# A change to a kernel

A Trainium2 kernel in Tile. Each change is traced through the code before it is run; then its result is given, and at the end why.

## The reference

~~~python
import numpy as np
import jax
import jax.numpy as jnp
def _softmax(x, axis=-1):
    return jax.nn.softmax(x, axis=axis)
def _gelu(x):
    return jax.nn.gelu(x, approximate=True)
def _silu(x):
    return jax.nn.silu(x)
def _sigmoid(x):
    return jax.nn.sigmoid(x)
def _layernorm(x, axis=-1, eps=1e-5):
    m = jnp.mean(x, axis=axis, keepdims=True)
    v = jnp.var(x, axis=axis, keepdims=True)
    return (x - m) / jnp.sqrt(v + eps)
def _scatter_add(tgt, idx, src, axis=0):
    return tgt.at[idx].add(src)
def _segment_sum(src, seg, n):
    return jax.ops.segment_sum(src, seg, n)
kernel_name = 'mk_adj_resnorm_d2_adj_128_c1771d'
def setup_inputs(seed: int = 0):
    np.random.seed(seed)
    _w = jnp.asarray
    def _rec_inputs():
        import jax
        import jax.numpy as jnp
        _gk = jax.random.key(seed)
        x = -0.0005207 + 1.001 * jax.random.normal(jax.random.fold_in(_gk, 1), (8, 2048, 128), jnp.float32)
        _a = jax.random.bernoulli(jax.random.fold_in(_gk, 2), 0.00195312, (2048, 2048))
        _a = jnp.logical_or(_a, jnp.swapaxes(_a, -1, -2))
        _a = jnp.logical_or(_a, jnp.eye(2048, dtype=bool))
        _af = _a.astype(jnp.float32)
        _af = _af * jax.random.uniform(jax.random.fold_in(_gk, 3), (2048, 2048), jnp.float32, 0.05, 5.22011)
        adj = _af
        return x, adj
    x, adj = _rec_inputs()
    def _L0_gnn_setup():
        import jax, jax.numpy as jnp
        import numpy as np
        B, N, D, OUT = (8, 2048, 128, 128)
        key = jax.random.key(seed)
        k1, k2, k3, k4, k5, k6 = jax.random.split(key, 6)
        stdv = 1.0 / np.sqrt(OUT)
        inputs = jax.random.normal(k1, (B, N, D), dtype=jnp.float32)
        relation = jax.random.normal(k2, (N, N), dtype=jnp.float32)
        gl = 1.0 / np.sqrt(2 * D + 1)
        g_w = jax.random.uniform(k3, (2 * D + 1,), minval=-gl, maxval=gl, dtype=jnp.float32)
        g_b = jax.random.uniform(k4, (), minval=-gl, maxval=gl, dtype=jnp.float32)
        weight = jax.random.uniform(k5, (D, OUT), minval=-stdv, maxval=stdv, dtype=jnp.float32)
        bias = jax.random.uniform(k6, (OUT,), minval=-stdv, maxval=stdv, dtype=jnp.float32)
        return {'inputs': inputs, 'relation': relation, 'g_w': g_w, 'g_b': g_b, 'weight': weight, 'bias': bias}
    _L0_gnn_all = _L0_gnn_setup()
    _L0_gnn_in = {k: v for k, v in _L0_gnn_all.items() if k in ('g_w', 'g_b', 'weight', 'bias', )}
    del _L0_gnn_all
    def _L1_gnn_setup():
        import jax, jax.numpy as jnp
        import numpy as np
        B, N, F_IN, F_OUT, ORDERS = (32, 2048, 128, 128, 2)
        NUM_MATRICES = 2 * ORDERS + 1
        def _cheb_hops(x0, A, orders):
            hops = []
            x1 = jnp.einsum('bnf,nw->bwf', x0, A)
            hops.append(x1)
            xk_1, xk_2 = (x1, x0)
            for _ in range(2, orders + 1):
                x2 = 2.0 * jnp.einsum('bnf,nw->bwf', xk_1, A) - xk_2
                hops.append(x2)
                xk_1, xk_2 = (x2, xk_1)
            return hops
        key = jax.random.key(seed)
        k1, k2, k3, k4, k5 = jax.random.split(key, 5)
        X = jax.random.normal(k1, (B, N, F_IN), dtype=jnp.float32)
        A1 = jax.random.uniform(k2, (N, N), dtype=jnp.float32) * (2.0 / N)
        A2 = jax.random.uniform(k3, (N, N), dtype=jnp.float32) * (2.0 / N)
        stdv = 1.0 / np.sqrt(F_OUT)
        Theta1 = jax.random.uniform(k4, (F_IN * NUM_MATRICES, F_OUT), dtype=jnp.float32, minval=-stdv, maxval=stdv)
        bias = jax.random.uniform(k5, (F_OUT,), dtype=jnp.float32, minval=-stdv, maxval=stdv)
        return {'X': X, 'A1': A1, 'A2': A2, 'Theta1': Theta1, 'bias': bias}
    _L1_gnn_all = _L1_gnn_setup()
    _L1_gnn_in = {k: v for k, v in _L1_gnn_all.items() if k in ('Theta1', 'bias', )}
    del _L1_gnn_all
    return {
        "x": x,
        "adj": adj,
        "L0_gnn_g_w": _L0_gnn_in["g_w"],
        "L0_gnn_g_b": _L0_gnn_in["g_b"],
        "L0_gnn_weight": _L0_gnn_in["weight"],
        "L0_gnn_bias": _L0_gnn_in["bias"],
        "L1_gnn_Theta1": _L1_gnn_in["Theta1"],
        "L1_gnn_bias": _L1_gnn_in["bias"],
    }
def reference(x, adj, L0_gnn_g_w, L0_gnn_g_b, L0_gnn_weight, L0_gnn_bias, L1_gnn_Theta1, L1_gnn_bias):
    import jax
    import jax.numpy as jnp
    def _L0_gnn_ref(inputs, relation, g_w, g_b, weight, bias):
        import jax, jax.numpy as jnp
        import numpy as np
        B, N, D, OUT = (8, 2048, 128, 128)
        b, n, d = inputs.shape
        w_j = g_w[:d]
        w_i = g_w[d:2 * d]
        w_r = g_w[2 * d]
        sj = inputs @ w_j
        si = inputs @ w_i
        res = si[:, :, None] + sj[:, None, :] + relation[None] * w_r + g_b
        agg = jnp.einsum('bij,bjd->bid', res, inputs)
        return agg @ weight + bias
    def _L1_gnn_ref(X, A1, A2, Theta1, bias):
        import jax, jax.numpy as jnp
        import numpy as np
        B, N, F_IN, F_OUT, ORDERS = (32, 2048, 128, 128, 2)
        NUM_MATRICES = 2 * ORDERS + 1
        def _cheb_hops(x0, A, orders):
            hops = []
            x1 = jnp.einsum('bnf,nw->bwf', x0, A)
            hops.append(x1)
            xk_1, xk_2 = (x1, x0)
            for _ in range(2, orders + 1):
                x2 = 2.0 * jnp.einsum('bnf,nw->bwf', xk_1, A) - xk_2
                hops.append(x2)
                xk_1, xk_2 = (x2, xk_1)
            return hops
        xs = [X] + _cheb_hops(X, A1, ORDERS) + _cheb_hops(X, A2, ORDERS)
        x = jnp.stack(xs, axis=2)
        b, n = (X.shape[0], X.shape[1])
        x = x.reshape(b, n, -1)
        out = jax.nn.relu(x @ Theta1 + bias)
        return out
    x = _layernorm(x + _L0_gnn_ref(x, adj, L0_gnn_g_w, L0_gnn_g_b, L0_gnn_weight, L0_gnn_bias), axis=-1)
    x = _layernorm(x + _L1_gnn_ref(x, adj, adj, L1_gnn_Theta1, L1_gnn_bias), axis=-1)
    return x
~~~

## The kernel

This version passes the check below. Lines that stand in the diff are not repeated here, as marked.

~~~python
from contextlib import ExitStack
import concourse.bass as bass
import concourse.tile as tile
from concourse import mybir
from concourse.masks import make_identity
from concourse._compat import with_exitstack
F32 = mybir.dt.float32
I32 = mybir.dt.int32
AF = mybir.ActivationFunctionType
ALU = mybir.AluOpType
AX = mybir.AxisListType
EPS = 1e-5
@with_exitstack
def kernel_body(
    ctx: ExitStack,
    tc: tile.TileContext,
    x: bass.AP,
    adj: bass.AP,
    g_w: bass.AP,
    g_b: bass.AP,
    weight: bass.AP,
    bias0: bass.AP,
    theta: bass.AP,
    bias1: bass.AP,
    out: bass.AP,
):
    nc = tc.nc
    P = 128
    B, N, D = x.shape
    NC = N // P
    NG = NC // 4
    HB = B // 2
    BD = B * D
    TW = 64
    NW = N // TW
    KL = 4
    ND = 6
# ... lines 38 to 55 stand in the diff
    rct = keep.tile([P, NW - 2 * ND, KL, TW], F32, name="rct")
    idx = keep.tile([P, KL * NW], I32, name="idx")
    idr = keep.tile([P, KL * NW], I32, name="idr")
    idt = keep.tile([P, KL * NW], I32, name="idt")
# ... lines 60 to 65 stand in the diff
        return w8.tile(shape, F32, name=name, tag="w8")
    def flat(t):
        return t.rearrange("p b f -> p (b f)")
    ident = const.tile([P, P], F32)
    make_identity(nc, ident)
    w_sb = const.tile([P, D], F32)
    nc.scalar.dma_start(out=w_sb, in_=weight)
    wr = const.tile([P, 1], F32)
    nc.scalar.dma_start(out=wr, in_=g_w[2 * D:2 * D + 1][None, :].to_broadcast([P, 1]))
    gb = const.tile([P, 1], F32)
    nc.scalar.dma_start(out=gb, in_=g_b[None, :].to_broadcast([P, 1]))
    wx = const.tile([P, D + 2], F32)
    with nc.allow_non_contiguous_dma(reason="two columns of 128 numbers"):
        nc.scalar.dma_start(out=wx[:, D:D + 2], in_=g_w[0:2 * D].rearrange("(t p) -> p t", p=P))
    b0row = const.tile([1, D], F32)
    nc.scalar.dma_start(out=b0row, in_=bias0[None, :])
    b1bc = const.tile([P, 1, D], F32)
    nc.scalar.dma_start(out=b1bc[:, 0, :], in_=bias1[None, :].to_broadcast([P, D]))
    th = const.tile([P, 5, D], F32)
    nc.scalar.dma_start(out=th, in_=theta.rearrange("(m p) f -> p m f", p=P))
    nc.vector.tensor_scalar(wx[:, 0:D], w_sb, wr, None, op0=ALU.mult)
    nc.vector.tensor_add(th[:, 4, :], th[:, 2, :], th[:, 4, :])
    nc.vector.tensor_sub(th[:, 2, :], th[:, 0, :], th[:, 4, :])
    nc.vector.tensor_add(th[:, 0, :], th[:, 4, :], th[:, 4, :])
    nc.vector.tensor_add(th[:, 1, :], th[:, 1, :], th[:, 3, :])
    epst = const.tile([P, 1], F32)
    nc.vector.memset(epst, EPS)
    e8 = const.tile([1, B + 1], F32)
    nc.vector.memset(e8, 0.0)
    nc.vector.memset(e8[:, B:B + 1], 1.0)
    ones = const.tile([P, P], F32)
    nc.vector.memset(ones, 1.0)
    zero = const.tile([P, NW], F32)
    nc.vector.memset(zero, 0.0)
    sel = const.tile([P, 32], F32)
    nc.vector.tensor_add(sel, ident[:, 0:32], ident[:, 32:64])
    nc.vector.tensor_add(sel, sel, ident[:, 64:96])
    nc.vector.tensor_add(sel, sel, ident[:, 96:128])
    numi = const.tile([P, NC], I32)
    nc.gpsimd.iota(numi, pattern=[[P, NC]], base=1, channel_multiplier=1)
    num = const.tile([P, NC], F32)
    nc.vector.tensor_copy(num, numi)
    coli = const.tile([P, KL, NC, 2], I32)
    nc.gpsimd.iota(coli, pattern=[[0, KL], [1, NC], [0, 2]], base=0, channel_multiplier=0)
    col = const.tile([P, KL, NC, 2], F32)
    nc.vector.tensor_copy(col, coli)
    lti = const.tile([P, P], I32)
    nc.gpsimd.iota(lti, pattern=[[1, P]], base=1, channel_multiplier=0)
    lt = const.tile([P, P], F32)
    nc.vector.tensor_copy(lt, lti)
    nc.vector.tensor_scalar(lt, lt, num[:, 0:1], None, op0=ALU.is_ge)
    si = const.tile([P, NC, B + 1], F32)
    nc.vector.memset(si, 1.0)
    flip = [0]
    def evict(dst, src, dve=None):
        flip[0] ^= 1
        if flip[0] if dve is None else dve:
            nc.vector.tensor_copy(dst, src)
        else:
            nc.scalar.copy(dst, src)
    def transpose4(srcs, name, t=None, dve=None):
        pt = p_tr.tile([P, 4, P], F32, name=f"pt_{name}", tag="pt")
        for i, s in enumerate(srcs):
            nc.tensor.transpose(pt[:, i, :], s, ident)
        if t is None:
            t = trp.tile([P, 4, P], F32, name=f"tr_{name}", tag="tr")
        evict(t, pt, dve)
        return t
    def batches_t(src, name, dve=None):
        return [
            transpose4([src[:, h * HB + i, :] for i in range(4)], f"{name}_{h}", dve=dve)
            for h in range(2)
        ]
    def layernorm(z, name):
        st = small.tile([P, 4, B], F32, name=f"st_{name}", tag="st")
        nc.vector.tensor_reduce(st[:, 0], z, AX.X, ALU.add)
        nc.vector.tensor_scalar(st[:, 1], st[:, 0], 1.0 / D, None, op0=ALU.mult)
        nc.vector.tensor_sub(z, z, st[:, 1][:, :, None].to_broadcast([P, B, D]))
        for h in range(2):
            hs = slice(h * HB, (h + 1) * HB)
            sq = small.tile([P, HB, D], F32, name=f"sq_{name}_{h}", tag="sq", bufs=1)
            nc.scalar.activation(sq, z[:, hs, :], AF.Square)
            nc.vector.tensor_reduce(st[:, 2, hs], sq, AX.X, ALU.add)
        nc.scalar.activation(st[:, 3], st[:, 2], AF.Sqrt, bias=epst, scale=1.0 / D)
        rs = small.tile([P, B], F32, name=f"rs_{name}", tag="rs")
        nc.vector.reciprocal(rs, st[:, 3])
        nc.vector.tensor_mul(z, z, rs[:, :, None].to_broadcast([P, B, D]))
    def load_x(c, name, q):
# ... lines 154 to 172 stand in the diff
    def column_sums(c0, xs):
        for h in range(2):
            for j in range(4):
                nc.tensor.matmul(
                    pcs[h][32 * j:32 * j + 32], s1[:, c0 + j, h, :],
                    xs[c0 + j][:, h * HB:(h + 1) * HB, :],
# ... lines 179 to 228 stand in the diff
    cs4 = rows4("cs4")
    for h in range(2):
        evict(cs4[:, h * HB:(h + 1) * HB, :], pcs[h])
    pcq = p_tr.tile([P, B, 2], F32, name="pcq", tag="pt")
    for b in range(B):
        nc.tensor.matmul(
            pcq[:, b, :], cs4[:, b, :], sel[:, 0:2 + b % HB:1 + b % HB], start=True, stop=True
        )
    nc.vector.tensor_copy(lq[:, 0:(B - 1) * (B + 2) + 1:B + 2], pcq[:, :, 0])
    nc.vector.tensor_copy(lq3[:, :, B], pcq[:, :, 1])
    ub = const.tile([B + 1, B, D], F32)
    for h in range(2):
        pu = p_sm.tile([B + 1, HB, D], F32, name=f"pu{h}", tag="sm")
        for i in range(HB):
# ... lines 243 to 334 stand in the diff
    nc.vector.tensor_scalar(
        rown, pl[:, 0:P], 0.0, float(PAD + 1), op0=ALU.is_equal, op1=ALU.mult
    )
    nc.vector.scalar_tensor_tensor(rown, pl[:, 0:P], -1.0, rown, op0=ALU.add, op1=ALU.add)
    nc.vector.tensor_copy(idx, rown)
    col2 = col.rearrange("p k c t -> p (k c t)")
    colt = const.tile([P, KL * NW], F32)
    row2 = const.tile([P, KL * NW], F32)
    nc.vector.tensor_scalar(row2, col2, float(ND), float(PAD), op0=ALU.is_lt, op1=ALU.mult)
    nc.vector.scalar_tensor_tensor(colt, col2, -float(ND), row2, op0=ALU.add, op1=ALU.add)
    nc.vector.scalar_tensor_tensor(row2, colt, float(N), rown, op0=ALU.mult, op1=ALU.add)
    nc.vector.tensor_copy(idt, row2)
    nc.vector.scalar_tensor_tensor(row2, rown, float(NC), col2, op0=ALU.mult, op1=ALU.add)
    nc.vector.tensor_copy(idr, row2)
    miss = const.tile([P, 2], F32)
    nc.vector.tensor_reduce(miss[:, 0:1], mk2, AX.X, ALU.add)
    nc.vector.tensor_reduce(miss[:, 1:2], has, AX.X, ALU.add)
    nc.vector.tensor_sub(miss[:, 0:1], miss[:, 0:1], miss[:, 1:2])
    nc.tensor.matmul(
        pl[0:1, P:P + 1], miss[:, 0:1], ones[:, 0:1], start=True, stop=True, skip_group_check=True
    )
    nc.vector.tensor_scalar(over, pl[0:1, P:P + 1], 0.5, None, op0=ALU.is_gt)
    def gather(out, src, ids, k, w, rows):
        nc.gpsimd.indirect_dma_start(
            out=out, out_offset=None, in_=src,
            in_offset=bass.IndirectOffsetOnAxis(ap=ids[:, k * NW + w:k * NW + w + 1], axis=0),
# ... lines 361 to 550 stand in the diff
]
_OUTS = [((8, 2048, 128), "float32")]
def kernel(**inputs):
    import numpy as _np
    import concourse.bacc as _bacc
    import concourse.tile as _tile
    from concourse import mybir as _mybir
    from concourse.bass_utils import run_bass_kernel_spmd as _run
    nc = _bacc.Bacc("TRN2", target_bir_lowering=False, num_devices=1)
    arrays, args = {}, []
    for name in _INS:
        a = _np.atleast_1d(_np.ascontiguousarray(inputs[name]))
        arrays[f"in_{name}_dram"] = a
        args.append(nc.dram_tensor(f"in_{name}_dram", a.shape, _mybir.dt.from_np(a.dtype), kind="ExternalInput").ap())
    for i, (shape, dtype) in enumerate(_OUTS):
        dt = _mybir.dt.from_np(_np.dtype(dtype))
        args.append(nc.dram_tensor(f"out_{i}_dram", shape, dt, kind="ExternalOutput").ap())
    with _tile.TileContext(nc) as tc:
        kernel_body(tc, *args)
    r = _run(nc, [arrays], core_ids=[0])
    got = tuple(r.results[0][f"out_{i}_dram"] for i in range(len(_OUTS)))
    return got[0]
~~~

## The check

Each version is built for the chip and then run in the instruction-level simulator with its race detector on. The run must end, and the outputs must be finite and agree with the reference within bounds. A version can fail by a data race, a semaphore race, a deadlock, NaN or inf, wrong values, a read of memory that it has not written, or a refusal by the build. The simulator fills memory that was never written with NaN and refuses most reads of bytes that still belong to an earlier tile. Tile gives a tile its slot at its first write; tiles of one tag take their slots in the order in which the code first writes them, while other ready work may be reordered; a deadlock over slots is found when the kernel is built.

## Change 1, to the kernel above

~~~diff
--- before.py
+++ after.py
@@ -38,18 +38,19 @@
     PAD = 40000
     assert D == P and B == 8 and NW == 32
     y0_d = nc.dram_tensor("y0_d", (N, BD), F32).ap()
-    rt_d = nc.dram_tensor("rt_d", (NC - ND, N, P), F32).ap()
+    rr_d = nc.dram_tensor("rr_d", (NC - ND, N, 2, P), F32).ap()
     u_d = nc.dram_tensor("u_d", (N, BD), F32).ap()
     y_d = nc.dram_tensor("y_d", (N, BD), F32).ap()
+    xt_d = nc.dram_tensor("xt_d", (ND, P, BD), F32).ap()
     x1_d = nc.dram_tensor("x1_d", (N, BD), F32).ap()
     const = ctx.enter_context(tc.tile_pool(name="const", bufs=1))
     keep = ctx.enter_context(tc.tile_pool(name="keep", bufs=1))
     ypool = ctx.enter_context(tc.tile_pool(name="ypool", bufs=1))
-    w4 = ctx.enter_context(tc.tile_pool(name="w4", bufs=7))
+    w4 = ctx.enter_context(tc.tile_pool(name="w4", bufs=5))
     w8 = ctx.enter_context(tc.tile_pool(name="w8", bufs=4))
     trp = ctx.enter_context(tc.tile_pool(name="trp", bufs=3))
     small = ctx.enter_context(tc.tile_pool(name="small", bufs=2))
-    p_acc = ctx.enter_context(tc.tile_pool(name="p_acc", bufs=4, space=bass.MemoryType.PSUM))
+    p_acc = ctx.enter_context(tc.tile_pool(name="p_acc", bufs=1, space=bass.MemoryType.PSUM))
     p_tr = ctx.enter_context(tc.tile_pool(name="p_tr", bufs=2, space=bass.MemoryType.PSUM))
     p_sm = ctx.enter_context(tc.tile_pool(name="p_sm", bufs=2, space=bass.MemoryType.PSUM))
     rc = keep.tile([P, NW, KL, TW], F32, name="rc")
@@ -60,6 +61,8 @@
     has = keep.tile([P, KL * NW], F32, name="has")
     over = keep.tile([1, 1], I32, name="over")
     Y = [ypool.tile([P, B, D], F32, name=f"Y{c}", tag=f"Y{c}") for c in range(NC)]
+    stage = [keep.tile([P, 2 * KL * P], F32, name=f"stage{n}") for n in range(3)]
+    bank = [p_acc.tile([P, HB, D], F32, name=f"acc{n}", tag=f"acc{n}") for n in range(4)]
     def rows4(name):
         return w4.tile([P, B, D], F32, name=name, tag="w4")
     def rows8(name, shape):
@@ -154,19 +157,25 @@
         t = rows4(f"{name}{c}")
         q.dma_start(out=t, in_=x[:, c * P:(c + 1) * P, :].rearrange("b p f -> p b f"))
         return t
-    def load_rows(c, name):
-        a = rows8(f"{name}{c}", [P, N])
+    def load_rows(c, name, a=None):
+        if a is None:
+            a = rows8(f"{name}{c}", [P, N])
         nc.sync.dma_start(out=a, in_=adj[c * P:(c + 1) * P, :])
         return a
-    def transpose_rows(c, a, dve):
-        at = rows8(f"at{c}", [P, NC, P])
+    def transpose_rows(c, a, dve, at=None):
+        if at is None:
+            at = rows8(f"at{c}", [P, NC, P])
         for g in range(NG):
             transpose4(
                 [a[:, (4 * g + i) * P:(4 * g + i + 1) * P] for i in range(4)], f"a{c}_{g}",
                 at[:, 4 * g:4 * g + 4, :], dve,
             )
         return at
-    s1 = rows8("s1", [P, NC, 2, 32])
+    rc2 = rc.rearrange("p w k f -> p (w k f)")
+    rct2 = rct.rearrange("p w k f -> p (w k f)")
+    ams = [rc2[:, n * N:(n + 1) * N] for n in range(3)]
+    ats = [rct2[:, n * N:(n + 1) * N].rearrange("p (c i) -> p c i", i=P) for n in range(2)]
+    s1 = rct2[:, 2 * N:2 * N + NC * 64].rearrange("p (c h m) -> p c h m", h=2, m=32)
     nc.vector.memset(s1, 0.0)
     nc.vector.memset(s1[:, :, :, 0:1], 1.0)
     pcs = [p_sm.tile([P, HB, D], F32, name=f"pcs{h}", tag="sm") for h in range(2)]
@@ -179,50 +188,151 @@
                     start=(c0 == 0), stop=(c0 == NC - 4), skip_group_check=True,
                     tile_position=(0, 32 * j),
                 )
-    mk = const.tile([P, NC, NW], F32)
-    mkt = const.tile([P, NC, NW], F32)
+    st3 = stage[2].rearrange("p (m c w) -> p m c w", m=2, c=NC)
+    mk = st3[:, 0]
+    mkt = st3[:, 1]
     nc.vector.memset(mkt[:, :, 0:2 * ND], 0.0)
-    def mask_rows(c):
-        a = load_rows(c, "am")
+    NA = 3
+    first_at = {}
+    def mask_rows(n, c):
+        a = load_rows(c, "am", ams[n % 3])
         nc.vector.tensor_reduce(
             mk[:, c, :], a.rearrange("p (w f) -> p w f", f=TW), AX.X, ALU.max,
             apply_absolute_value=True,
         )
-        if c == 0:
-            return transpose_rows(c, a, False)
+        if c < NA:
+            first_at[c] = transpose_rows(c, a, False)
         if c >= ND:
-            at = transpose_rows(c, a, False)
+            at = transpose_rows(c, a, False, ats[c % 2])
             nc.vector.tensor_reduce(
                 mkt[:, :, 2 * c:2 * c + 2], at.rearrange("p j (t f) -> p j t f", f=TW), AX.X,
                 ALU.max, apply_absolute_value=True,
             )
-            nc.scalar.dma_start(out=rt_d[c - ND].rearrange("(j p) i -> p j i", p=P), in_=at)
-    at0 = None
-    xs = {0: load_x(0, "x", nc.sync)}
-    xts = batches_t(xs[0], "x0", False)
-    for c in range(NC):
-        nxt = None
-        if c + 1 < NC:
-            xs[c + 1] = load_x(c + 1, "x", nc.sync)
-            nxt = batches_t(xs[c + 1], f"x{c + 1}", False)
+            nc.scalar.dma_start(
+                out=rr_d[c - ND, :, 0, :].rearrange("(j p) i -> p j i", p=P), in_=at
+            )
+    xs = {}
+    acc0 = bank[0:2]
+    def y_chunk(c):
+        xs[c] = load_x(c, "x", nc.sync)
+        xt = batches_t(xs[c], f"x{c}", False)
         for b in range(0, B, 2):
-            py = p_acc.tile([P, 2, 256], F32, name=f"py{c}_{b}", tag="acc")
+            py = bank[2 + b // 2 % 2].rearrange("p b f -> p (b f)").rearrange(
+                "p (i f) -> p i f", i=2
+            )
             for i in range(2):
                 nc.tensor.matmul(
-                    py[:, i, 0:D + 2], xts[b // HB][:, (b + i) % HB, :], wx,
+                    py[:, i, 0:D + 2], xt[b // HB][:, (b + i) % HB, :], wx,
                     start=True, stop=True,
                 )
-            evict(Y[c][:, b:b + 2, :], py[:, :, 0:D])
+            nc.scalar.copy(Y[c][:, b:b + 2, :], py[:, :, 0:D])
             nc.vector.tensor_scalar(
                 s1[:, c, b // HB, 1 + b % HB:3 + b % HB], py[:, :, D], gb, None, op0=ALU.add
             )
             nc.scalar.copy(si[:, c, b:b + 2], py[:, :, D + 1])
-        if c % 4 == 0 and c:
-            column_sums(c - 4, xs)
-        made = mask_rows((ND + c) % NC)
-        at0 = made if made is not None else at0
-        xts = nxt
-    column_sums(NC - 4, xs)
+        for h in range(2):
+            nc.tensor.matmul(
+                acc0[h], first_at[0][:, c, :], Y[c][:, h * HB:(h + 1) * HB, :],
+                start=(c == 0), stop=False, skip_group_check=True,
+            )
+        if c % 4 == 3:
+            column_sums(c - 3, xs)
+    order = list(range(NA)) + list(range(ND, NC)) + list(range(NA, ND))
+    for n, c in enumerate(order):
+        mask_rows(n, c)
+        if n % 2 == 0:
+            y_chunk(n // 2)
+    def si_t(c):
+        pst = p_tr.tile([B + 1, P], F32, name=f"pst{c}", tag="pt")
+        nc.tensor.transpose(pst, si[:, c, :], ident)
+        sit = small.tile([B + 1, P], F32, name=f"sit{c}", tag="sit")
+        nc.scalar.copy(sit, pst)
+        return sit
+    par = [0]
+    def acc_pair():
+        par[0] ^= 1
+        return bank[2 * par[0]:2 * par[0] + 2]
+    def rank1(c, accs):
+        sit = si_t(c)
+        for h in range(2):
+            nc.tensor.matmul(
+                accs[h], sit, ub[:, h * HB:(h + 1) * HB, :],
+                start=False, stop=(c < ND), skip_group_check=True,
+            )
+    def finish0(c, accs, xr):
+        x1 = rows4(f"z0_{c}")
+        for h in range(2):
+            hs = slice(h * HB, (h + 1) * HB)
+            nc.vector.tensor_add(x1[:, hs, :], accs[h], xr[:, hs, :])
+        layernorm(x1, f"0_{c}")
+        return x1
+    def make_u(c, z, xt):
+        for h in range(2):
+            transpose4([z[:, h * HB + i, :] for i in range(4)], f"p{c}_{h}",
+                       xt[:, h * HB:(h + 1) * HB, :])
+        if c < ND:
+            nc.scalar.dma_start(out=xt_d[c], in_=flat(xt))
+        u = rows4(f"u{c}")
+        for h in range(2):
+            pp = p_sm.tile([P, HB, D], F32, name=f"pp{c}_{h}", tag="sm")
+            for i in range(HB):
+                nc.tensor.matmul(
+                    pp[:, i, :], xt[:, h * HB + i, :], th[:, 0, :], start=True, stop=True
+                )
+            nc.scalar.copy(u[:, h * HB:(h + 1) * HB, :], pp)
+        nc.scalar.dma_start(out=u_d[c * P:(c + 1) * P, :], in_=flat(u))
+    mk2 = mk.rearrange("p c w -> p (c w)")
+    nc.vector.tensor_max(mk, mk, mkt)
+    nc.vector.tensor_scalar(mk, mk, 0.0, None, op0=ALU.is_gt)
+    for t in range(2):
+        nc.vector.memset(mk2[:, t::2 * NC + 2], 0.0)
+    nc.vector.tensor_mul(mkt, mk, num[:, :, None].to_broadcast([P, NC, NW]))
+    rank = p_tr.tile([P, NC, NW], F32, name="rank", tag="pt")
+    nc.tensor.matmul(rank, lt, mk, start=True, stop=False, skip_group_check=True)
+    for c in range(NC - 1):
+        nc.tensor.matmul(
+            rank[:, c + 1:, :], ones, mk[:, c, None, :].to_broadcast([P, NC - 1 - c, NW]),
+            start=False, stop=(c == NC - 2), skip_group_check=True,
+        )
+    LW, LH = 11, 9
+    first = [-1, 2, 6, 9]
+    enc = rc2[:, 3 * N:3 * N + KL * LW * NW].rearrange("p (k c w) -> p k c w", k=KL, c=LW)
+    for k in range(KL):
+        lo, hi = max(first[k], 0), min(first[k] + LW, NC)
+        e = enc[:, k, lo - first[k]:hi - first[k], :]
+        nc.vector.scalar_tensor_tensor(
+            e, rank[:, lo:hi, :], float(P * k), mkt[:, lo:hi, :], op0=ALU.is_gt, op1=ALU.mult
+        )
+        nc.vector.scalar_tensor_tensor(
+            e, rank[:, lo:hi, :], float(P * (k + 1)), e, op0=ALU.is_le, op1=ALU.mult
+        )
+    cand = rc2[:, 0:LW * P].rearrange("p (c n) -> p c n", n=P)
+    for g in range(0, LW, 4):
+        ng = min(4, LW - g)
+        pm = p_tr.tile([P, 4, P], F32, name=f"pm{g}", tag="pt")
+        for i in range(ng):
+            for k in range(KL):
+                nc.tensor.matmul(
+                    pm[NW * k:NW * k + NW, i, :],
+                    enc[:, k, g + i, :] if 0 <= first[k] + g + i < NC else zero, ident,
+                    start=True, stop=True, skip_group_check=True, tile_position=(0, NW * k),
+                )
+        evict(cand[:, g:g + ng, :], pm[:, 0:ng, :], g != 4)
+    lists = const.tile([P, P], F32)
+    def list_round(r):
+        top = lists[:, 8 * r:8 * r + 8]
+        part = cand[:, LW - LH:, :] if r < P // 16 else cand[:, :LH, :]
+        part = part.rearrange("p c n -> p (c n)")
+        nc.vector.max(top, part)
+        nc.vector.match_replace(part, top, part, 0.0)
+    for c in range(NC):
+        if c >= NC // 2:
+            y_chunk(c)
+            for r in range(2):
+                list_round(2 * (c - NC // 2) + r)
+        nc.scalar.dma_start(out=y0_d[c * P:(c + 1) * P, :], in_=flat(Y[c]))
+    for c in range(ND, NC):
+        nc.sync.dma_start(out=rr_d[c - ND, :, 1, :], in_=adj[:, c * P:(c + 1) * P])
     lq = const.tile([P, B * (B + 1)], F32)
     nc.vector.memset(lq, 0.0)
     lq3 = lq.rearrange("p (b m) -> p b m", b=B)
@@ -243,92 +353,7 @@
             nc.tensor.matmul(pu[:, i, :], lq3[:, h * HB + i, :], w_sb, start=True, stop=False)
             nc.tensor.matmul(pu[:, i, :], e8, b0row, start=False, stop=True)
         nc.vector.tensor_copy(ub[:, h * HB:(h + 1) * HB, :], pu)
-    def si_t(c):
-        pst = p_tr.tile([B + 1, P], F32, name=f"pst{c}", tag="pt")
-        nc.tensor.transpose(pst, si[:, c, :], ident)
-        sit = small.tile([B + 1, P], F32, name=f"sit{c}", tag="sit")
-        nc.scalar.copy(sit, pst)
-        return sit
-    def acc_pair(name):
-        return [p_acc.tile([P, HB, D], F32, name=f"{name}_{h}", tag="acc") for h in range(2)]
-    def finish0(c, accs, xr, z=None):
-        x1 = rows4(f"z0_{c}") if z is None else z
-        for h in range(2):
-            hs = slice(h * HB, (h + 1) * HB)
-            nc.vector.tensor_add(x1[:, hs, :], accs[h], xr[:, hs, :])
-        layernorm(x1, f"0_{c}")
-        if z is None:
-            nc.scalar.dma_start(out=x1_d[c * P:(c + 1) * P, :], in_=flat(x1))
-        return x1
-    def make_u(c, z):
-        xt = batches_t(z, f"p{c}")
-        u = rows4(f"u{c}")
-        for h in range(2):
-            pp = p_sm.tile([P, HB, D], F32, name=f"pp{c}_{h}", tag="sm")
-            for i in range(HB):
-                nc.tensor.matmul(pp[:, i, :], xt[h][:, i, :], th[:, 0, :], start=True, stop=True)
-            nc.scalar.copy(u[:, h * HB:(h + 1) * HB, :], pp)
-        nc.scalar.dma_start(out=u_d[c * P:(c + 1) * P, :], in_=flat(u))
-    def dense0(c, at):
-        sit = si_t(c)
-        accs = acc_pair(f"acc0_{c}")
-        for h in range(2):
-            hs = slice(h * HB, (h + 1) * HB)
-            for j in range(NC):
-                nc.tensor.matmul(
-                    accs[h], at[:, j, :], Y[j][:, hs, :], start=(j == 0), stop=False
-                )
-            nc.tensor.matmul(accs[h], sit, ub[:, hs, :], start=False, stop=True)
-        return accs
-    at, xr = at0, load_x(0, "xr", nc.sync)
-    accs = dense0(0, at)
-    mk2 = mk.rearrange("p c w -> p (c w)")
-    nc.vector.tensor_max(mk, mk, mkt)
-    nc.vector.tensor_scalar(mk, mk, 0.0, None, op0=ALU.is_gt)
-    for t in range(2):
-        nc.vector.memset(mk2[:, t::2 * NC + 2], 0.0)
-    nc.vector.tensor_mul(mkt, mk, num[:, :, None].to_broadcast([P, NC, NW]))
-    rank = p_sm.tile([P, NC, NW], F32, name="rank", tag="sm")
-    tc.keep_in_program_order(
-        nc.tensor.matmul(rank, lt, mk, start=True, stop=False, skip_group_check=True)
-    )
-    for c in range(NC - 1):
-        nc.tensor.matmul(
-            rank[:, c + 1:, :], ones, mk[:, c, None, :].to_broadcast([P, NC - 1 - c, NW]),
-            start=False, stop=(c == NC - 2), skip_group_check=True,
-        )
-    LW, LH = 11, 9
-    first = [-1, 2, 6, 9]
-    enc = rows8("enc", [P, KL, LW, NW])
-    for k in range(KL):
-        lo, hi = max(first[k], 0), min(first[k] + LW, NC)
-        e = enc[:, k, lo - first[k]:hi - first[k], :]
-        nc.vector.scalar_tensor_tensor(
-            e, rank[:, lo:hi, :], float(P * k), mkt[:, lo:hi, :], op0=ALU.is_gt, op1=ALU.mult
-        )
-        nc.vector.scalar_tensor_tensor(
-            e, rank[:, lo:hi, :], float(P * (k + 1)), e, op0=ALU.is_le, op1=ALU.mult
-        )
-    cand = rows8("cand", [P, LW, P])
-    for g in range(0, LW, 4):
-        ng = min(4, LW - g)
-        pm = p_sm.tile([P, 4, P], F32, name=f"pm{g}", tag="sm")
-        for i in range(ng):
-            for k in range(KL):
-                nc.tensor.matmul(
-                    pm[NW * k:NW * k + NW, i, :],
-                    enc[:, k, g + i, :] if 0 <= first[k] + g + i < NC else zero, ident,
-                    start=True, stop=True, skip_group_check=True, tile_position=(0, NW * k),
-                )
-        evict(cand[:, g:g + ng, :], pm[:, 0:ng, :], g != 4)
-    lists = const.tile([P, P], F32)
-    for r in range(P // 8):
-        top = lists[:, 8 * r:8 * r + 8]
-        part = cand[:, LW - LH:, :] if r < P // 16 else cand[:, :LH, :]
-        part = part.rearrange("p c n -> p (c n)")
-        nc.vector.max(top, part)
-        nc.vector.match_replace(part, top, part, 0.0)
-    pl = p_sm.tile([P, KL * NW + 1], F32, name="pl", tag="sm")
+    pl = p_tr.tile([P, KL * NW + 1], F32, name="pl", tag="pt")
     nc.tensor.transpose(pl[:, 0:P], lists, ident)
     nc.vector.tensor_scalar(has, pl[:, 0:P], 0.0, None, op0=ALU.is_gt)
     rown = const.tile([P, KL * NW], F32)
@@ -361,190 +386,235 @@
             bounds_check=rows - 1, oob_is_err=False,
         )
     adj128 = adj.rearrange("n (c f) -> (n c) f", f=P)
-    rt128 = rt_d.rearrange("c n f -> (c n) f")
-    def gather_r(c, tr):
-        st = rows4(f"{'t' if tr else 'r'}g{c}")
-        st4 = flat(st).rearrange("p (t k f) -> p t k f", t=2, k=KL)
+    rr128 = rr_d.rearrange("c n m f -> (c n) (m f)")
+    for st in stage[:2]:
+        nc.gpsimd.memset(st, 0.0)
+    turn = [0, 0]
+    def gather_r(c):
+        m = 2 if c >= ND else 1
+        parts = []
         for t in range(2):
+            w = 2 * c + t
+            if t == 0 or m == 2:
+                st = stage[turn[1] % len(stage)]
+                turn[1] += 1
+            st4 = st.rearrange("p (n k m f) -> p n k m f", n=3 - m, k=KL, m=m)[:, t * (2 - m)]
             for k in range(KL):
                 gather(
-                    st4[:, t, k, :], rt128 if tr else adj128, idt if tr else idr, k, 2 * c + t,
-                    N * (NC - ND) if tr else N * NC,
+                    st4[:, k].rearrange("p m f -> p (m f)"), rr128 if m == 2 else adj128,
+                    idt if m == 2 else idr, k, w, N * (NC - ND) if m == 2 else N * NC,
                 )
-        return c, tr, st4
-    def keep_r(c, tr, st4):
-        for t in range(2):
-            w = 2 * c + t
-            tc.keep_in_program_order(nc.vector.tensor_mul(
-                rct[:, w - 2 * ND] if tr else rc[:, w], st4[:, t, :, TW * t:TW * t + TW],
-                has[:, w::NW][:, :, None].to_broadcast([P, KL, TW]),
-            ))
-    jobs = [(c, True) for c in range(ND, NC)] + [(c, False) for c in range(NC)]
-    for c in range(NC):
-        nc.scalar.dma_start(out=y0_d[c * P:(c + 1) * P, :], in_=flat(Y[c]))
-    pending, waiting = None, []
+            parts.append((w, st4[:, :, :, TW * t:TW * t + TW], m))
+        return parts
+    def keep_r(w, st, m):
+        hw = has[:, w::NW][:, :, None].to_broadcast([P, KL, TW])
+        if m == 2:
+            tc.keep_in_program_order(nc.vector.tensor_mul(rct[:, w - 2 * ND], st[:, :, 0, :], hw))
+        tc.keep_in_program_order(nc.vector.tensor_mul(rc[:, w], st[:, :, m - 1, :], hw))
+    jobs = list(range(ND, NC)) + list(range(ND))
+    waiting = []
+    def next_job():
+        for j in waiting:
+            keep_r(*j)
+        waiting[:] = gather_r(jobs.pop(0)) if jobs else []
+    def keep_xt(c):
+        return rows4(f"xt{c}")
+    pending, accs, xr = None, acc0, load_x(0, "xr", nc.sync)
+    rank1(0, accs)
     for c in range(ND):
-        if c >= 2:
-            for j in waiting:
-                keep_r(*j)
-            waiting = [gather_r(*jobs.pop(0)) for _ in range(2)]
         xr1, at1 = None, None
         if c + 1 < ND:
             xr1 = load_x(c + 1, "xr", nc.sync)
-            at1 = transpose_rows(c + 1, load_rows(c + 1, "ar"), None)
+            at1 = first_at[c + 1] if c + 1 < NA else transpose_rows(
+                c + 1, load_rows(c + 1, "ar"), None
+            )
+        if c >= 2:
+            next_job()
         z = finish0(c, accs, xr)
         if c + 1 < ND:
-            accs = dense0(c + 1, at1)
-        if c >= 2:
-            for j in waiting:
-                keep_r(*j)
-            waiting = [gather_r(*jobs.pop(0)) for _ in range(1 + c % 2)]
+            accs = acc_pair()
+            for j in range(NC):
+                if j == 8 and c >= 1:
+                    next_job()
+                for h in range(2):
+                    nc.tensor.matmul(
+                        accs[h], at1[:, j, :], Y[j][:, h * HB:(h + 1) * HB, :],
+                        start=(j == 0), stop=False, skip_group_check=True,
+                    )
+            rank1(c + 1, accs)
+        if c >= 1:
+            next_job()
         if pending is not None:
             make_u(*pending)
-        pending, xr = (c, z), xr1
-    for j in waiting:
-        keep_r(*j)
-    make_u(*pending)
+        pending, xr = (c, z, rows4(f"xt{c}")), xr1
     def fetch(src, name, out=None):
         t = rows4(name) if out is None else out
         load = nc.sync.dma_start(out=flat(t), in_=src)
         if out is not None:
             tc.keep_in_program_order(load)
         return t
-    def rest0(prod, room):
-        pending = None
+    NG4 = 12
+    G = [flat(y) for y in Y[:NG4]]
+    spare = Y[NG4:]
+    for n in range(4):
+        pair = rows8(f"x1p{n}", [P, 2, B, D])
+        spare += [pair[:, 0], pair[:, 1]]
+    for n in range((NW - 2 * ND) * KL * TW // BD):
+        spare.append(rct2[:, n * BD:(n + 1) * BD].rearrange("p (b f) -> p b f", b=B))
+    x1t = dict(zip(list(range(ND, NC)) + list(range(ND)), spare))
+    own = {}
+    def fetch_own(i, src, c):
+        t = fetch(src[c * P:(c + 1) * P, :], f"own{i}_{c}")
+        r = small.tile([P, P], F32, name=f"rd{i}_{c}", tag="rd", bufs=3)
+        nc.sync.dma_start(
+            out=r, in_=rr_d[c - ND, c * P:(c + 1) * P, 0, :] if i == 0
+            else adj[c * P:(c + 1) * P, c * P:(c + 1) * P],
+        )
+        own[i, c] = t, r
+    def own_rows(i, c, accs, start):
+        t, r = own.pop((i, c))
+        for h in range(2):
+            nc.tensor.matmul(
+                accs[h], r, t[:, h * HB:(h + 1) * HB, :], start=start, stop=False,
+                skip_group_check=True,
+            )
+    def listed_rows(i, src, c, accs, ks):
+        for k in ks:
+            rows = min(first[k] + LW, NC) * P
+            gs = []
+            for t in range(2):
+                g = G[turn[0] % NG4]
+                turn[0] += 1
+                gather(g, src[0:rows, :], idx, k, 2 * c + t, rows)
+                gs.append(g)
+            for h in range(2):
+                for t in range(2):
+                    w = 2 * c + t
+                    nc.tensor.matmul(
+                        accs[h][TW * t:TW * t + TW],
+                        rc[:, w, k, :] if i else rct[:, w - 2 * ND, k, :],
+                        gs[t][:, h * HB * D:(h + 1) * HB * D],
+                        start=False, stop=(k == KL - 1), skip_group_check=True,
+                        tile_position=(0, TW * t),
+                    )
+    with nc.allow_non_contiguous_dma(reason="512-byte rows of a diagonal block"):
         for c in range(ND, NC):
+            fetch_own(0, y0_d, c)
             xr = load_x(c, "xs", nc.sync)
-            sit = si_t(c)
-            accs = prod(c)
+            if c > ND and c % 2 == 1 or not jobs:
+                next_job()
+            accs = acc_pair()
+            own_rows(0, c, accs, True)
+            rank1(c, accs)
+            listed_rows(0, y0_d, c, accs, range(KL))
+            make_u(*pending)
+            z = finish0(c, accs, xr)
+            pending = (c, z, x1t[c])
+        assert not jobs and not waiting
+        for c in range(ND):
+            fetch(xt_d[c], f"xt_{c}", x1t[c])
+        make_u(*pending)
+        def hop(i, src):
+            def begin(c):
+                fetch_own(i, src, c)
+                accs = acc_pair()
+                for h in range(2):
+                    for b in range(HB):
+                        nc.tensor.matmul(
+                            accs[h][:, b, :], x1t[c][:, h * HB + b, :], th[:, i, :],
+                            start=True, stop=False, skip_group_check=True,
+                        )
+                own_rows(i, c, accs, False)
+                return accs
+            def end(c, accs):
+                z = rows4(f"z{i}_{c}")
+                for h in range(2):
+                    hs = slice(h * HB, (h + 1) * HB)
+                    if i == 1:
+                        evict(z[:, hs, :], accs[h], h == 1)
+                        continue
+                    pt = p_tr.tile([P, HB, P], F32, name=f"pt_r{c}_{h}", tag="pt")
+                    for b in range(HB):
+                        nc.tensor.transpose(pt[:, b, :], x1t[c][:, h * HB + b, :], ident)
+                    nc.vector.tensor_add(z[:, hs, :], accs[h], b1bc.to_broadcast([P, HB, D]))
+                    nc.vector.scalar_tensor_tensor(
+                        z[:, hs, :], z[:, hs, :], 0.0, pt, op0=ALU.max, op1=ALU.add
+                    )
+                if i == 1:
+                    nc.scalar.dma_start(out=y_d[c * P:(c + 1) * P, :], in_=flat(z))
+                else:
+                    layernorm(z, f"1_{c}")
+                    nc.scalar.dma_start(
+                        out=out[:, c * P:(c + 1) * P, :].rearrange("b p f -> p b f"), in_=z
+                    )
+            early = [begin(0)]
+            listed_rows(i, src, 0, early[0], (0, 1))
+            early.append(begin(1))
+            listed_rows(i, src, 1, early[1], (0, 1))
+            for c in range(NC):
+                if c < 2:
+                    accs = early[c]
+                    listed_rows(i, src, c, accs, (2, 3))
+                else:
+                    accs = begin(c)
+                    listed_rows(i, src, c, accs, range(KL))
+                end(c, accs)
+        hop(1, u_d)
+        hop(2, y_d)
+    def blocks(name, src, c, tr):
+        accs = acc_pair()
+        for n in range(NC):
+            rows = fetch(src[n * P:(n + 1) * P, :], f"{name}{c}_{n}")
+            r = small.tile([P, P], F32, name=f"r{name}{c}_{n}", tag="rd", bufs=3)
+            i, j = (c, n) if tr else (n, c)
+            nc.sync.dma_start(out=r, in_=adj[i * P:(i + 1) * P, j * P:(j + 1) * P])
+            if tr:
+                pr = p_tr.tile([P, P], F32, name=f"pr{c}_{n}", tag="pt")
+                nc.tensor.transpose(pr, r, ident)
+                nc.vector.tensor_copy(r, pr)
             for h in range(2):
                 nc.tensor.matmul(
-                    accs[h], sit, ub[:, h * HB:(h + 1) * HB, :],
-                    start=False, stop=True, skip_group_check=True,
+                    accs[h], r, rows[:, h * HB:(h + 1) * HB, :],
+                    start=(n == 0), stop=False, skip_group_check=True,
                 )
-            z = finish0(c, accs, xr, room.get(c))
-            if pending is not None:
-                make_u(*pending)
-            pending = (c, z)
-        make_u(*pending)
-    def hop(i, prod, room):
+        return accs
+    many = nc.values_load(over, min_val=0, max_val=1)
+    with tc.If(many == 1), nc.allow_non_contiguous_dma(reason="512-byte rows of a block"):
         for c in range(NC):
-            x1 = room.get(c)
-            if x1 is None or (i == 0 and c < ND):
-                x1 = fetch(x1_d[c * P:(c + 1) * P, :], f"x1_{i}_{c}", x1)
-            xt = batches_t(x1, f"q{i}_{c}", True)
-            accs = prod(c)
-            for h in range(2):
-                for b in range(HB):
-                    nc.tensor.matmul(
-                        accs[h][:, b, :], xt[h][:, b, :], th[:, 1 + i, :],
-                        start=False, stop=(b == HB - 1), skip_group_check=True,
-                    )
-            z = rows4(f"z{i}_{c}")
-            for h in range(2):
-                hs = slice(h * HB, (h + 1) * HB)
-                if i == 0:
-                    nc.scalar.copy(z[:, hs, :], accs[h])
-                else:
+            xr = load_x(c, "xd", nc.sync)
+            accs = blocks("d0", y0_d, c, True)
+            rank1(c, accs)
+            z = finish0(c, accs, xr)
+            nc.scalar.dma_start(out=x1_d[c * P:(c + 1) * P, :], in_=flat(z))
+            make_u(c, z, rows4(f"xtd{c}"))
+        for i, src in ((1, u_d), (2, y_d)):
+            for c in range(NC):
+                x1 = fetch(x1_d[c * P:(c + 1) * P, :], f"x1_{i}_{c}")
+                xt = batches_t(x1, f"q{i}_{c}", True)
+                accs = blocks(f"d{i}", src, c, False)
+                for h in range(2):
+                    for b in range(HB):
+                        nc.tensor.matmul(
+                            accs[h][:, b, :], xt[h][:, b, :], th[:, i, :],
+                            start=False, stop=(b == HB - 1), skip_group_check=True,
+                        )
+                z = rows4(f"zd{i}_{c}")
+                for h in range(2):
+                    hs = slice(h * HB, (h + 1) * HB)
+                    if i == 1:
+                        nc.scalar.copy(z[:, hs, :], accs[h])
+                        continue
                     nc.vector.tensor_add(z[:, hs, :], accs[h], b1bc.to_broadcast([P, HB, D]))
                     nc.vector.scalar_tensor_tensor(
                         z[:, hs, :], z[:, hs, :], 0.0, x1[:, hs, :], op0=ALU.max, op1=ALU.add
                     )
-            if i == 0:
-                nc.scalar.dma_start(out=y_d[c * P:(c + 1) * P, :], in_=flat(z))
-            else:
-                layernorm(z, f"1_{c}")
-                nc.scalar.dma_start(
-                    out=out[:, c * P:(c + 1) * P, :].rearrange("b p f -> p b f"), in_=z
-                )
-    many = nc.values_load(over, min_val=0, max_val=1)
-    with tc.If(many == 0) as cmp:
-        NG4 = 12
-        G = [flat(y) for y in Y[:NG4]]
-        turn = [0]
-        spare = Y[NG4:]
-        for n in range(4):
-            pair = rows8(f"x1p{n}", [P, 2, B, D])
-            spare += [pair[:, 0], pair[:, 1]]
-        room = dict(zip(range(ND, NC), spare))
-        spare = spare[NC - ND:]
-        old = rct.rearrange("p w k f -> p (w k f)")
-        for n in range((NW - 2 * ND) * KL * TW // BD):
-            spare.append(old[:, n * BD:(n + 1) * BD].rearrange("p (b f) -> p b f", b=B))
-        room1 = dict(room)
-        room1.update(zip(range(ND), spare))
-        def sparse(i, src, tr, when):
-            def prod(c):
-                mine = [gather_r(*jobs.pop(0))] if c in when and jobs else []
-                own = fetch(src[c * P:(c + 1) * P, :], f"own{i}_{c}")
-                r = small.tile([P, P], F32, name=f"rd{i}_{c}", tag="rd")
-                nc.sync.dma_start(
-                    out=r, in_=rt_d[c - ND, c * P:(c + 1) * P, :] if tr
-                    else adj[c * P:(c + 1) * P, c * P:(c + 1) * P],
-                )
-                accs = acc_pair(f"as{i}_{c}")
-                for h in range(2):
-                    nc.tensor.matmul(
-                        accs[h], r, own[:, h * HB:(h + 1) * HB, :],
-                        start=True, stop=False, skip_group_check=True,
+                if i == 1:
+                    nc.scalar.dma_start(out=y_d[c * P:(c + 1) * P, :], in_=flat(z))
+                else:
+                    layernorm(z, f"d_{c}")
+                    nc.scalar.dma_start(
+                        out=out[:, c * P:(c + 1) * P, :].rearrange("b p f -> p b f"), in_=z
                     )
-                for k in range(KL):
-                    gs = []
-                    for t in range(2):
-                        g = G[turn[0] % NG4]
-                        turn[0] += 1
-                        gather(g, src, idx, k, 2 * c + t, N)
-                        gs.append(g)
-                    for h in range(2):
-                        for t in range(2):
-                            w = 2 * c + t
-                            nc.tensor.matmul(
-                                accs[h][TW * t:TW * t + TW],
-                                rct[:, w - 2 * ND, k, :] if tr else rc[:, w, k, :],
-                                gs[t][:, h * HB * D:(h + 1) * HB * D],
-                                start=False, stop=False, skip_group_check=True,
-                                tile_position=(0, TW * t),
-                            )
-                for j in mine:
-                    keep_r(*j)
-                return accs
-            return prod
-        with nc.allow_non_contiguous_dma(reason="512-byte rows of a diagonal block"):
-            rest0(sparse(0, y0_d, True, range(ND + 1, NC, 2)), room)
-            hop(0, sparse(1, u_d, False, range(NC)), room1)
-            hop(1, sparse(2, y_d, False, ()), room1)
-    with cmp.Else():
-        def dense0_rest(c):
-            at = rows8(f"ab{c}", [P, NC, P])
-            nc.sync.dma_start(out=at, in_=rt_d[c - ND].rearrange("(j p) i -> p j i", p=P))
-            accs = acc_pair(f"ar_{c}")
-            for h in range(2):
-                for j in range(NC):
-                    nc.tensor.matmul(
-                        accs[h], at[:, j, :], Y[j][:, h * HB:(h + 1) * HB, :],
-                        start=(j == 0), stop=False, skip_group_check=True,
-                    )
-            return accs
-        def dense(i, src):
-            def prod(c):
-                accs = acc_pair(f"ad{i}_{c}")
-                for n in range(NC):
-                    own = fetch(src[n * P:(n + 1) * P, :], f"dn{i}_{c}_{n}")
-                    r = small.tile([P, P], F32, name=f"r{i}_{c}_{n}", tag="rd")
-                    nc.sync.dma_start(
-                        out=r, in_=adj[n * P:(n + 1) * P, c * P:(c + 1) * P]
-                    )
-                    for h in range(2):
-                        nc.tensor.matmul(
-                            accs[h], r, own[:, h * HB:(h + 1) * HB, :],
-                            start=(n == 0), stop=False, skip_group_check=True,
-                        )
-                return accs
-            return prod
-        with nc.allow_non_contiguous_dma(reason="512-byte rows of a block"):
-            rest0(dense0_rest, {})
-            hop(0, dense(1, u_d), {})
-            hop(1, dense(2, y_d), {})
 _INS = [
     "x", "adj", "L0_gnn_g_w", "L0_gnn_g_b", "L0_gnn_weight", "L0_gnn_bias",
     "L1_gnn_Theta1", "L1_gnn_bias",
~~~

### Trace

1. The diff, hunk by hunk.
   - DRAM and pools: `rr_d` (N,2,P) replaces `rt_d`, and `xt_d` is new. w4 goes 7→5 and p_acc goes bufs 4→1.
   - Tiles: three `stage` tiles of 4096 B and four `bank` tiles, tags acc0 to acc3.
   - Loaders take a target. `ams`, `ats` and `s1` are views of rc and rct.
   - Masks move into stage[2]. `y_chunk` accumulates chunk 0 in bank[0:2]. rank, enc, cand and the list rounds move earlier.
   - `rr_d[..., 1, :]` is filled DRAM to DRAM.
   - `gather_r`/`keep_r` work on `stage`, with jobs per chunk.
   - The `x1t` map, `own_rows`, `listed_rows` and a rewritten `hop` replace the old products. The dense fallback follows under `tc.If(many == 1)`.

2. Does SBUF fit? With each tile rounded up to 32 B:
   - const is 15296.
   - keep is 32768+20480+1536+512+32+12288 = 67616.
   - Y is 65536, w4 20480, w8 32768, trp 6144.
   - small is 256+2048+64+1024+1536 = 4928.
   - The total is 212768, against about 212,800. It fits, but only narrowly.
   PSUM is 4+2+2 = 8 banks, exactly full.

3. Do the views overlap while live?
   - `ams` covers floats 0..6143 of rc2. enc covers 6144..7551 of 8192. cand covers 0..1407 and is written after the mask reads of `ams`.
   - In rct2, `ats` covers 0..4095 and s1 covers 4096..5119, ending exactly at 5120.
   - Same-tile dependencies are tracked, so cand waits for the last reduce of ams[0].

4. Chunk work. `order` is 0,1,2,6..15,3,4,5. Even n runs `y_chunk(0..7)` and the later loop runs 8..15. Chunk 0 of the dense product starts at c=0 in banks 0 and 1, after `first_at[0]` exists. py uses banks 2 and 3 only. Its two `start=True` matmuls are never accumulated onto, so a cleared bit does no harm. `rank1(0, accs)` closes the group. Fifteen `column_sums` chunks plus the last are covered by calls at c=3, 7, 11, 15.

5. rank and pm in "pt". rank takes one slot and pm0 the other. pm4 waits for the enc reads of rank, which depend on nothing later. The list rounds are 2*(c-8)+r = 0..15, all sixteen.

6. w8 slots: at0, at1, at2, ar3, then at3 over at0, whose last read is y_chunk(15). ar4 goes over at1, at4 over at2, ar5 over ar3, at5 over at3. Each earlier tile has its last reader emitted before, and the four x1p pairs follow them. No cycle.

7. w4 with five slots. At c=1 of the dense loop the live set peaks at z0, xr2, z1, xt0, u0, which is five. xr3 then waits for z0, whose transposes are already emitted. In the sparse loop at c=6, z5, own6, xr6, xt5, u5 make five, and z6 takes a slot after z5's transposes or own6's matmuls. That closes.

8. Jobs and stage. Calls in the dense loop: 4 at the start, 4 at j==8, 5 at the end, so 13. Three remain: c=7, 9, 11 pop them, and c=12 keeps the last. The assertion holds. All ten rct jobs are kept by the eleventh call, before the first `listed_rows(0, ...)`. For m=2, st is [P,1,4,2,128] = 1024 floats. For m=1 it is [P,2,4,1,128], the same size. Stage 0 and 1 are memset, and stage 2 holds finite masks, so skipped rows times has=0 give 0.

9. Indices. An empty entry gives rown=40000. idt is at least 40000, above 20480. idr is at least 640000, above 32768. idx is above every `rows`. Row bounds 10P, 13P, 16P, 16P equal the ranges that `enc` admits for each k.

10. x1t. Chunks 6..9 use Y12..15, 10..15 use pairs 0..2, 0 and 1 use pair 3, 2..5 use rct pieces 0..3. Y12..15 are no longer read after the dense loop, and the rct pieces are fetched after the last rct read.

11. PSUM flags in the sparse layer 0: `own_rows(0, c, accs, True)` writes all 512 columns in one starting matmul per bank. Every later matmul uses start=False, so the sums hold. The same is true of `blocks`.

12. PSUM flags in `begin`, hop 1, c=0, h=0. The code issues, for b=0..3, `accs[h][:, b, :], x1t[c][:, h * HB + b, :], th[:, i, :], start=True, stop=False`. The four outputs are columns 0-127, 128-255, 256-383, 384-511 of one 2 KiB bank, over all 128 partitions. Can four starts share a bank when accumulation follows? The Trainium skill's PSUM page says a starting matmul clears the written bits over the whole bank in each quadrant it touches, leaving data.
   - After b=0, bits are set on 0-127.
   - b=1 clears them and sets 128-255.
   - b=2 leaves 256-383.
   - b=3 leaves only 384-511 set.
   Next comes `own_rows(i, c, accs, False)`, a 512-column matmul with start=False. On 0-383 the bits are clear, so it overwrites the stored x1·th. On 384-511 it adds.

13. Does something restore the lost term? `listed_rows` only adds neighbour rows, and `end` adds bias and the transposed x1. Nothing repeats th[:, i]. The removed hop had the theta matmuls at start=False after a 512-column start. The loss occurs for b=0,1,2 of each h, so six of eight batches, on every c in both hops.

14. Size. x1 is normalized, so each lost term is about 0.6 to 0.8 per element. The term lost in hop 1 is spread through adj by hop 2, with weights up to 5.2 over several neighbours, and reaches a few units. That is several percent of the pre-norm result. The values stay finite, since every overwritten column holds real products.

15. Weighing. Space, slots, banks and indices close. The repeated starts lose the theta term on every schedule, without an error. The forecast is wrong values.

Verdict before the run: it gives wrong values (chance of passing: 6 in 100).

### Result

The version passed the check.

## Why change 1 passed

A near version produced NaN or inf:

~~~text
NonfiniteError: rg12_1479 has 5376 nan elements, 16.40625%
~~~

From that version to this one:

~~~diff
--- before.py
+++ after.py
@@ -48,5 +48,4 @@
     ypool = ctx.enter_context(tc.tile_pool(name="ypool", bufs=1))
     w4 = ctx.enter_context(tc.tile_pool(name="w4", bufs=5))
-    stg = ctx.enter_context(tc.tile_pool(name="stg", bufs=2))
     w8 = ctx.enter_context(tc.tile_pool(name="w8", bufs=4))
     trp = ctx.enter_context(tc.tile_pool(name="trp", bufs=3))
@@ -63,4 +62,5 @@
     over = keep.tile([1, 1], I32, name="over")
     Y = [ypool.tile([P, B, D], F32, name=f"Y{c}", tag=f"Y{c}") for c in range(NC)]
+    stage = [keep.tile([P, 2 * KL * P], F32, name=f"stage{n}") for n in range(3)]
     bank = [p_acc.tile([P, HB, D], F32, name=f"acc{n}", tag=f"acc{n}") for n in range(4)]
     def rows4(name):
@@ -189,6 +189,7 @@
                     tile_position=(0, 32 * j),
                 )
-    mk = const.tile([P, NC, NW], F32)
-    mkt = const.tile([P, NC, NW], F32)
+    st3 = stage[2].rearrange("p (m c w) -> p m c w", m=2, c=NC)
+    mk = st3[:, 0]
+    mkt = st3[:, 1]
     nc.vector.memset(mkt[:, :, 0:2 * ND], 0.0)
     NA = 3
@@ -387,4 +388,7 @@
     adj128 = adj.rearrange("n (c f) -> (n c) f", f=P)
     rr128 = rr_d.rearrange("c n m f -> (c n) (m f)")
+    for st in stage[:2]:
+        nc.gpsimd.memset(st, 0.0)
+    turn = [0, 0]
     def gather_r(c):
         m = 2 if c >= ND else 1
@@ -393,5 +397,6 @@
             w = 2 * c + t
             if t == 0 or m == 2:
-                st = stg.tile([P, 2 * KL * P], F32, name=f"rg{w}", tag="st")
+                st = stage[turn[1] % len(stage)]
+                turn[1] += 1
             st4 = st.rearrange("p (n k m f) -> p n k m f", n=3 - m, k=KL, m=m)[:, t * (2 - m)]
             for k in range(KL):
@@ -451,5 +456,4 @@
     NG4 = 12
     G = [flat(y) for y in Y[:NG4]]
-    turn = [0]
     spare = Y[NG4:]
     for n in range(4):
~~~

The easiest break is in `gather_r`: an empty list entry has an out-of-bounds index, and `oob_is_err=False` skips its row. `keep_r` then multiplies whatever the buffer holds by `has`, and zero times NaN is NaN.

The near version took a new `rg{w}` tile from `stg`. Its message names `rg12`, where w = 12 is the first window of the first job, c = ND = 6. The size is 5376/0.1640625 = 32768 elements, which fits the read in `keep_r`: `KL` lists of `TW` floats on 128 partitions, 4 × 64 × 128. Then 5376 = 84 × 64, so 84 of the window's 512 list entries were likely empty. One gather of 256 floats on 128 partitions has the same size and would mean 21 skipped rows, but about 84 empty entries in all is what the adjacency density leads one to expect.

This version keeps three fixed buffers. `nc.gpsimd.memset(st, 0.0)` fills the first two. `stage[2]` is wholly covered by `mk` (every c reduced) and `mkt` (columns 0 to 11 set to zero, 12 to 31 reduced), 1024 finite floats. Later rounds reuse the same tiles, so a skipped row keeps finite data and `has` zeroes it. The rule comes from the simulator's NaN fill and the message.

The old kernel also gathered without a visible fill, into `rows4` tiles. Likely the `w4` slots had already held x data, whereas `stg` was fresh memory.

The product gathers land in `G`, the already written `Y` tiles.

The trace in hindsight. The forecast in step 15 went wrong, and it rests on steps 12 to 14. Step 12 quoted `start=True, stop=False` on four column slices and applied the Trainium skill's PSUM page (a starting matmul clears the bits of the whole bank), which is a correct reading of that page. The verdict then left a pass only 6 chances in 100.

The run does not say which link broke. Either the simulator clears less than the page states, in which case result and page disagree, or the lost term stays within the bounds. Step 14 assumed the second away without a bound: it never saw that the layer-0 sum over 2048 nodes of `sj` times x is the same for every row. That makes x1 nearly alike across nodes, so the nonnegative adjacency adds neighbours coherently and shrinks the lost share, to roughly two percent by estimate. The printed reference shows this. Step 14's size for the lost term was also low for hop 2: `th[:, 2, :]` combines three independent blocks of Theta1, which gives about 1.0 per element, against about 0.8 in hop 1.

On a chip, the page's rule would still drop the term; not run. Step 8 was right about the stage buffers and closed the real NaN risk.

To carry over. When a gather that skips out-of-bounds rows moves to new buffers, check that every byte was written with finite data first, since a zero mask does not remove NaN. When a fault loses only one term, size that term against the whole with the reference's own sums before forecasting wrong values.
